# A change to a kernel

A Trainium2 kernel in raw Bass. Each change is traced through the code before it is run; then its result is given, and at the end why.

## The inputs

From the reference program:

~~~python
kernel_name = 'mk_perceiver_d1_seqx_r2_e9bed4'
~~~

The reference program's inputs, by name, type and shape:

~~~text
x: float32 [4, 128, 512]
ctx_1024: float32 [4, 2048, 512]
L0_xattn_Wq: float32 [512, 1024]
L0_xattn_bq: float32 [1024]
L0_xattn_Wk: float32 [512, 1024]
L0_xattn_bk: float32 [1024]
L0_xattn_Wv: float32 [512, 1024]
L0_xattn_bv: float32 [1024]
L0_xattn_Wo: float32 [1024, 512]
L0_xattn_bo: float32 [512]
L0_attn_head_mask: float32 [16]
L0_attn_qkv_w: float32 [1536, 512]
L0_attn_qkv_b: float32 [1536]
L0_attn_fc_w: float32 [512, 512]
L0_attn_fc_b: float32 [512]
L0_ffn_sim_matrix: float32 [512, 16]
L0_ffn_gates: float32 [16]
L0_ffn_q_proj: float32 [16, 512, 128]
L0_ffn_k_proj: float32 [16, 512, 128]
L0_ffn_v_proj: float32 [16, 512, 128]
L0_ffn_o_proj: float32 [16, 128, 512]
~~~

## The kernel

This version passes the check below. Parts that the changes do not touch are left out, as marked.

~~~python
import math
from collections import deque, namedtuple
from contextlib import ExitStack
import concourse.bass as bass
from concourse import mybir
F32 = mybir.dt.float32
F32R = mybir.dt.float32r
I32 = mybir.dt.int32
ALU = mybir.AluOpType
ACT = mybir.ActivationFunctionType
AX = mybir.AxisListType
P = 128
BANK = 512
EPS = 1e-5
STAGE_SLOTS = 4
class Shapes:
    def __init__(self, x, ctx, gates):
        self.NB, self.TQ, self.D = x.shape
        self.S = ctx.shape[1] * P
        self.C = self.D // P
        self.E = gates.shape[0]
        self.H, self.HD = 16, 64
        self.HW = self.H * self.HD
        self.NP = self.H // 2
        self.SB = self.S // BANK
        self.NC = self.S // P
        self.HALF = self.NP // 2
LN_STEPS = ("stats_done", "mv_done", "var_done", "std_done", "rstd_done", "xn_done")
def make_identity(nc, pool, ident, sem):
    nc.gpsimd.memset(ident[:], 0.0).then_inc(sem, 1)
    pool.wait_ge(sem, 1)
    nc.gpsimd.affine_select(out=ident[:], in_=ident[:], compare_op=ALU.not_equal, fill=1.0, base=0,
                            pattern=[[-1, P]], channel_multiplier=1).then_inc(sem, 1)
class Shared:
    def __init__(self, ctx, nc, Z):
        sb = lambda name, shape, dt=F32: ctx.enter_context(nc.sbuf_tensor(name, shape, dt))
        self.ident = sb("ident", [P, P])
        self.x2 = sb("x2", [P, Z.NB * Z.D])
        self.wv_at = nc.sbuf_base
        self.wv = sb("wv", [P, 2, Z.C, BANK], F32R)
        self.wk = sb("wk", [P, 2, 2, Z.C, P], F32R)
        self.stage = sb("stage", [P, STAGE_SLOTS, Z.D])
        self.gate = sb("gate", [P, 4, Z.E])
        self.stats, self.mv = sb("stats", [P, Z.NB * 6]), sb("mv", [P, Z.NB * 2])
def weight_parts(Z, M, item, raw):
    if item[0] == "wk":
        return raw.rearrange("p (k n) -> p k n", k=Z.C), M.wk[:, item[1] % 2, 0], M.wk[:, item[1] % 2, 1]
    return raw, M.wv[:, 0, item[2]], M.wv[:, 1, item[2]]
SELF_HD = 32
SELF_ORDER = (0, 1, 3, 2)
NEG = -3e38
NORM_EPS = 1e-12
EG = 4
Cross = namedtuple("Cross", "xs k_psum pv_done v_psum stats_done chunk_lo")
NO_BANK = ("ln", "lr", "gate", "gc", "const", "cs", "sr", "wt", "ee", "en")
TAIL_STEPS = {114: "lr0", 115: "lr1", 116: "lr2", 117: "lr3", 119: "lr4", 120: "gate", 121: "ln0 sx0", 122: "ln1", 123:
              "sx1", 124: "ln2", 125: "sx2", 131: "sk0", 133: "sq0 tq0", 134: "sv0 sq1 const tk0", 135: "sk1"}
TAIL = """sl00 sl01 sl02 tk1 sr00 sr01 sv1 tq1 sp00 sl03 sr02 sx3 sp01 sl10 sq3 sr03 sr10 sp02 sl11 sk3 sp03 sp10 tq3 tk3 cs sw0 sv3 sl12
sl13 sr11 sr12 sq2 wt0 sf0 sp11 sl30 sr13 sl31 sk2 sr30 sp12 sp13 sp30 sw1 sl32 sl33 sr31 sr32 sv2 tq2 sh0 sf1 sr33 sp31 tk2 wt1
sl20 sr20 sh1 sl21 sp32 sp33 sl22 sim sw3 wt2 gl0 sr21 sr22 gc0 y00 sf3 sl23 sp20 sp21 y01 sr23 y10 sp22 y11 sp23 sw2 sf2 y20
sh3 wt3 sh2 y21 gl1 gc1 y30 y31 y03 wt4 y02 y13 y12 y23 wt5 wt6 y22 y33 y32"""
def items_of(names):
    items = []
    for name in names.split():
        kind = name.rstrip("0123456789")
        items.append((kind,) + tuple(int(d) for d in name[len(kind):]))
    return items
class Plan:
    LAG_EXP, LAG_TURN, LAG_WEIGH = 5, 6, 8
    def __init__(self, Z):
        NB, NC, NP, SB, C = Z.NB, Z.NC, Z.NP, Z.SB, Z.C
        self.STEPS = NP * SB
        self.TOTAL = NB * self.STEPS
        self.LAST = self.TOTAL + 7
        self.HALVES = 2 * NB
        half = self.STEPS // 2
        self.products = {t: [] for t in range(self.LAST + 1)}
        for h in range(1, self.HALVES):
            for n in range(NC):
                self.products[half * h + (4 if n < 5 else 6 if n < 11 else 8)].append(("v", h, n))
        self.outs = []
        for b in range(NB):
            at = b * self.STEPS
            groups = [(at + 25, 0, 4), (at + 40, 4, 8)]
            if b == NB - 1:
                groups = [(at + 25, 0, 4), (at + 32, 4, 6), (at + 36, 6, 7), (at + 39, 7, 8)]
            for t, first, last in groups:
                self.products[t].append(("o", b, first, last))
        for t, names in TAIL_STEPS.items():
            self.products[t] = items_of(names) + self.products[t] if t == self.LAST else self.products[t] + items_of(names)
        self.outs = [x for t in self.products for x in self.products[t] if x[0] == "o"]
        self.rest = items_of(TAIL)
        self.rest += self.experts()
        self.first = []
        for j, chunks in enumerate(((0, 1, 2), (3, 4), (5,), (6, 7), (8,), (9, 10), (11,), (12, 13), (14,), (15,))):
            self.first += [("v", 0, n) for n in chunks]
            if j == 0:
                self.first.append(("x",))
            elif j <= NP:
                self.first.append(("q", j - 1))
        ring = [x for x in self.first if x[0] == "v"]
        banks, last = deque(range(3)), {}
        self.bank, self.earlier, self.nth, self.unit, counts = {}, {}, {}, {}, {}
        def place(x):
            if x[0] in NO_BANK or x in self.bank:
                return
            for y in [x[:2] + (r,) for r in range(4)] if x[0] == "sl" else [x]:
                place_one(y)
        at = {x: n for n, x in enumerate(self.rest)}
        def place_one(x):
            if x in at:
                banks.remove(soonest := min(banks, key=lambda bank: at.get(last[bank], -1)))
                banks.appendleft(soonest)
            bank = banks.popleft()
            banks.append(bank)
            self.bank[x], self.earlier[x], last[bank] = bank, last.get(bank), x
            counts[x[0]] = counts.get(x[0], 0) + 1
            self.nth[x] = counts[x[0]]
        for x in self.first:
            if x[0] == "v":
                place(x)
        for t in range(self.LAST + 1):
            if t % 2 == 0:
                for x in [("k", t), ("k", t + 1)] * (t < self.TOTAL) + self.products[t] + self.products[t + 1]:
                    place(x)
        banks.extend((3, 4, 5, 6, 7))
        last.update({3: ("t", 0), 4: ("t", 1), 5: ("t", 0), 6: ("t", 1), 7: ("a",)})
        for x in self.rest:
            place(x)
        units = [x for t in self.products for x in self.products[t] if x[0] == "sl"] + [x for x in self.rest if x[0] == "sl"]
        self.unit = {x[1:]: n for n, x in enumerate(units)}
        self.rank = {b: n for n, b in enumerate(SELF_ORDER)}
        self.y_last = {x[1]: self.nth[x] for x in self.rest if x[0] == "y"}
        outs = [x for x in self.rest if x[0] == "eo"]
        self.last_out = {x[2]: n for n, x in enumerate(outs)}
        self.same_rows = {x: [z for z in outs[:n] if z[2] == x[2]][-1] for n, x in enumerate(outs) if any(z[2] == x[2] for z in outs[:n])}
        work = [(2 - self.STEPS, ("ctx", 0, n)) for n in range(NC)]
        work += [(SB * i - 3, ("wk", i)) for i in range(2, NB * NP)]
        work += [(half * h - 6 + c, ("wv", h, c)) for h in range(1, self.HALVES) for c in range(C)]
        work += [(self.STEPS * b - 3 + n // 4 + n % 4 // 2, ("ctx", b, n)) for b in range(1, NB + 1) for n in range(NC)]
        work.sort(key=lambda w: (w[0], ("ctx", "wk", "wv").index(w[1][0]), w[1]))
        self.staged = [x for _, x in work]
        self.slot = {x: n % STAGE_SLOTS for n, x in enumerate(self.staged)}
        self.filled = {x: 16 * (n // STAGE_SLOTS + 1) for n, x in enumerate(self.staged)}
        self.weight_count, self.splits = {}, {t: [] for t in range(self.LAST + 1)}
        for t, x in work:
            if x[0] != "ctx":
                self.weight_count[x] = len(self.weight_count) + 1
            if t >= 0:
                self.splits[t].append(x)
        self.LAST_WEIGHT = len(self.weight_count)
        loads = [(work[max(n - STAGE_SLOTS, 0)][0], 0, n, x) for n, x in enumerate(self.staged)]
        loads += [(SB * i - 3, 1, i, ("q", i)) for i in range(2, NB * NP)]
        loads += [(half * k + (9 if k % 2 == 0 else 10), 2, k, ("wo", k)) for k in range(1, 2 * NB)]
        self.loads = [x for *_, x in sorted(loads[NC:])]
    def group(self, n):
        return SELF_ORDER[2 * n:2 * n + 2]
    def experts(self):
        rest = []
        follow = {(4, 0): [("wt", 7)], (5, 0): [("wt", 8)], (6, 0): [("wt", 9)], (7, 0): [("wt", 10)], (8, 0): [("wt", 11)],
                  (8, 1): [("eq", 0), ("eq", 1)], (8, 3): [("es",)], (9, 0): [("wt", 12)], (9, 1): [("ee",)], (9, 3): [("en",)],
                  (10, 0): [("wt", 13)], (10, 1): [("ep",)], (11, 0): [("wt", 14)],
                  (11, 1): [("ea", SELF_ORDER[0])], (11, 2): [("ea", SELF_ORDER[1])], (11, 3): [("ea", SELF_ORDER[2])]}
        for m in range(4, 12):
            for n, b in enumerate(SELF_ORDER):
                rest += [("y", m, b)] + follow.get((m, n), [])
        outs = [("eo", m, b, e) for m in range(12, 16) for pair in (SELF_ORDER[:2], SELF_ORDER[2:]) for e in range(EG) for b in pair]
        for n, x in enumerate(outs):
            rest += [x] + [("ea", SELF_ORDER[3])] * (n == 1) + [("wt", 15)] * (n == 2)
        return rest
PRE = [("wv", 0, c) for c in range(4)] + [("wk", 0), ("wk", 1)]
class Tail:
    KINDS = ("sx", "sq", "sk", "sv", "tq", "tk", "sl", "sp", "sw", "sf", "sh", "sim", "gl", "y", "eq", "es", "ep", "ea", "eo")
    def __init__(self, ctx, nc, Z, M, G, ps, W, kst_at, prob_at, wo_at, pT_at, v_at):
        self.nc, self.Z, self.M, self.G, self.ps, self.W = nc, Z, M, G, ps, W
        NB, C, D, E = Z.NB, Z.C, Z.D, Z.E
        KB = 1024
        at = lambda name, shape, where, dt=F32: nc.alloc_sbuf_tensor_at("t_" + name, shape, dt, offset=where)
        sb = lambda name, shape, dt=F32: ctx.enter_context(nc.sbuf_tensor("t_" + name, shape, dt))
        sem = lambda name: ctx.enter_context(nc.semaphore("t_" + name))
        self.H, self.HD, self.R = 16, SELF_HD, P // SELF_HD
        H, HD, R = self.H, self.HD, self.R
        wk_at, stage_at = M.wv_at + 16 * KB, M.wv_at + 24 * KB
        self.xn = sb("xn", [P, D])
        self.rstd, self.rstd2 = sb("rstd", [P, NB]), sb("rstd2", [P, NB])
        self.hm_b, self.hmT = sb("hm_b", [P, H]), sb("hmT", [P, R])
        self.hm2 = sb("hm2", [P, 2, R])
        self.negm, self.sums, self.rinv = sb("negm", [P, 4, R]), sb("sums", [P, 4, R]), sb("rinv", [P, 4, R])
        self.var, self.var2 = sb("var", [P, NB]), sb("var2", [P, NB])
        self.bits, self.near, self.minus = sb("bits", [P, E], I32), sb("near", [P, E]), sb("minus", [P, E])
        self.xT = at("xT", [P, 2, C, NB * P], M.wv_at, F32R)
        self.bias = at("bias", [P, 4, D], wk_at)
        self.hhi = at("hhi", [P, C, NB * P], stage_at, F32R)
        self.hlo = at("hlo", [P, C, NB * P], wo_at, F32R)
        self.qn, self.kn = at("qn", [P, D], kst_at), at("kn", [P, D], kst_at + 2 * KB)
        self.qT, self.kT = at("qT", [P, 2, R, P], kst_at + 4 * KB), at("kT", [P, 2, R, P], kst_at + 8 * KB)
        self.v, self.vb = at("v", [P, 2, H, HD], kst_at + 12 * KB), at("vb", [P, H, HD], kst_at + 16 * KB)
        self.prob = ([at(f"prob{n}", [P, R, P], kst_at + (18 + 2 * n) * KB) for n in range(4)]
                     + [at(f"prob{n}", [P, R, P], pT_at + 2 * (n - 4) * KB) for n in range(4, 6)])
        self.pT = at("pT", [P, 2 * R, R, P], prob_at + 16 * KB)
        self.ao = at("ao", [P, 2, C, P], pT_at + 4 * KB, F32R)
        self.xn2 = at("xn2", [P, D], pT_at + 8 * KB)
        self.g = at("g", [P, 16, NB, E], pT_at + 12 * KB)
        self.raw = at("raw", [P, 3, C, BANK], v_at)
        small = [v_at + 24 * KB]
        def part(name, shape, dt=F32):
            where, small[0] = small[0], small[0] + -(-4 * math.prod(shape[1:]) // 32) * 32
            return at(name, shape, where, dt)
        self.sm, self.sm_split, self.sq = part("sm", [P, C, E]), part("sm_split", [P, C, 2 * E], F32R), part("sq", [P, C, E])
        self.ones, self.cmask, self.rev = part("ones", [P, P]), part("cmask", [P, P]), part("rev", [P, E])
        self.square, self.norm, self.simn = part("square", [P, NB]), part("norm", [P, NB]), part("simn", [P, E])
        self.share = part("share", [P, NB])
        self.sims = part("sims", [P, E])
        self.lgs, self.lg0, self.lg = part("lgs", [P, NB, E]), part("lg0", [P, NB, E]), part("lg", [P, NB, E])
        self.g1, self.rw = part("g1", [P, 8, NB]), part("rw", [P, NB, E])
        self.mx, self.nmx = part("mx", [P, NB]), part("nmx", [P, NB])
        self.esums, self.erinv = part("esums", [P, NB]), part("erinv", [P, NB])
        assert small[0] <= v_at + 32 * KB
        self.acc = [at("acc0", [P, NB, EG, P], M.wv_at), at("acc1", [P, NB, EG, P], M.wv_at + 8 * KB),
                    at("acc2", [P, NB, EG, P], prob_at + 16 * KB)]
        self.qkv = at("qkv", [P, 3, NB, P], kst_at)
        self.eqT = at("eqT", [P, 2, NB * P], kst_at + 6 * KB)
        self.eprob, self.eprobT = at("eprob", [P, NB, P], kst_at + 10 * KB), at("eprobT", [P, NB, P], kst_at + 12 * KB)
        self.eao = at("eao", [P, 2, NB, P], kst_at + 14 * KB, F32R)
        self.psum = {k: sem(k + "_psum") for k in self.KINDS}
        self.out = {k: sem(k + "_out") for k in self.KINDS}
        self.hm_in, self.sim_in, self.bias_in, self.gate_in = sem("hm_in"), sem("sim_in"), sem("bias_in"), sem("gate_in")
        self.tile_in = [sem(f"tile_in{n}") for n in range(3)]
        self.stored = sem("stored")
        self.hm_done, self.gate_done, self.egate_done = sem("hm_done"), sem("gate_done"), sem("egate_done")
# ... lines 231 to 241 left out
    BY_POOL = (0, 1, 2, 13, 14, 15)
    def weight(self, m):
        block = slice(m % 4 * BANK, (m % 4 + 1) * BANK)
        return self.W[:, 0, :, block], self.W[:, 1, :, block]
    def weight_ready(self, eng, m):
        eng.wait_ge(self.whi_done, m + 1)
        if m in self.BY_POOL:
            eng.wait_ge(self.wlo_pool, self.BY_POOL.index(m) + 1)
        else:
            eng.wait_ge(self.wlo_dve, len([n for n in range(m) if n not in self.BY_POOL]) + 1)
    def tokens(self, b):
        return slice(b * P, (b + 1) * P)
    def bank(self, item):
        return self.ps[:, self.G.bank[item]]
    def sync(self, sp, X, projections, fc_b, qkv_b, out):
        G, NB = self.G, self.Z.NB
        sp.wait_ge(X.k_psum, G.TOTAL)
        for n in range(3):
            sp.dma_start(self.bias[:, n], qkv_b[n:n + 1].broadcast_to([P, self.Z.D])).then_inc(self.bias_in, 16)
        sp.dma_start(self.bias[:, 3], fc_b.rearrange("(a d) -> a d", a=1).broadcast_to([P, self.Z.D])).then_inc(self.bias_in, 16)
        sp.wait_ge(X.pv_done, 2 * G.TOTAL)
        for m in range(16):
            if m >= 3:
# ... lines 265 to 271 left out
    def pool_begin(self, pool, head_mask, head_maskT, gates):
        pool.dma_start(self.hm_b[:], head_mask.rearrange("(a d) -> a d", a=1).broadcast_to([P, self.H])).then_inc(self.hm_in, 16)
        pool.dma_start(self.hmT[:], head_maskT).then_inc(self.hm_in, 16)
        pool.dma_start(self.M.gate[:, 0], gates.rearrange("(a e) -> a e", a=1).broadcast_to([P, self.Z.E])).then_inc(self.gate_in, 16)
    def pool(self, pool, X, item, sim_matrix):
        nc, G, kind = self.nc, self.G, item[0]
# ... lines 278 to 291 left out
        elif kind == "sr":
# ... lines 293 to 295 left out
            nc.gpsimd.tensor_tensor(p[:], p[:], self.rinv[:, u % 4, :, None].broadcast_to([P, self.R, P]), ALU.mult
                                    ).then_inc(self.norm_done, 1)
        elif kind == "const":
            pool.wait_ge(X.pv_done, 2 * G.TOTAL)
            pool.dma_start(self.sm[:], sim_matrix.rearrange("(c p) e -> p c e", p=P)).then_inc(self.sim_in, 16)
            nc.gpsimd.memset(self.ones[:], 1.0).then_inc(self.const_done, 1)
# ... lines 302 to 312 left out
    def tensor(self, pe, X, item, bank_free):
        nc, G, Z, kind = self.nc, self.G, self.Z, item[0]
        if kind not in self.KINDS:
            return
        C, R, HD, W, E = Z.C, self.R, self.HD, self.W, Z.E
# ... lines 318 to 324 left out
        def passes(out, a, w, terms):
            for n, (i, j, c) in enumerate(terms):
                mm = nc.tensor.matmul(out, a(i, c), w(j, c), start=n == 0, stop=n == len(terms) - 1)
            return mm
        def turn(parts):
            for n, part in enumerate(parts):
                mm = nc.tensor.transpose(ps[:, n * P:(n + 1) * P], part, ident[:])
            return mm
# ... lines 333 to 421 left out
    def logits(self, pe, b, bank_free):
        G, R, HD = self.G, self.R, self.HD
# ... lines 424 to 435 left out
    def scalar(self, act, X, item):
        nc, G, Z, kind = self.nc, self.G, self.Z, item[0]
        C, R = Z.C, self.R
        nth = G.nth.get(item, 0)
        if kind == "sx":
            b = item[1]
            act.wait_ge(self.psum[kind], nth)
            if nth == 1:
                act.wait_ge(X.v_psum, Z.NC * G.HALVES)
            nc.scalar.copy(self.xT[:, 0, :, self.tokens(b)], self.bank(item).rearrange("p (c t) -> p c t", c=C)).then_inc(self.xhi_done, 1)
        elif kind == "tk":
# ... lines 447 to 467 left out
        elif kind == "sh":
            b = item[1]
            act.wait_ge(self.psum[kind], nth)
            nc.scalar.copy(self.hhi[:, :, self.tokens(b)], self.bank(item).rearrange("p (c t) -> p c t", c=C)).then_inc(self.hhi_done, 1)
        elif kind == "gate":
            act.wait_ge(self.gate_in, 16)
            nc.scalar.activation(self.M.gate[:, 1], self.M.gate[:, 0], ACT.Exp, scale=-1.0).then_inc(self.egate_done, 1)
        elif kind == "cs":
            act.wait_ge(self.sim_in, 16)
# ... lines 477 to 501 left out
    def step(self, dve, ins):
        self.steps += 1
        ins.then_inc(self.chain, 1)
        dve.wait_ge(self.chain, self.steps)
    def root(self, dve, x, y, part):
        V, E = self.nc.vector, x.shape[-1]
        bits, near, minus = self.bits[:, :E], self.near[:, :E], self.minus[:, :E]
        if part == 0:
            V.tensor_scalar(minus, x, -0.5, None, ALU.mult)
            self.step(dve, V.tensor_scalar(bits, x.bitcast(I32), 1, None, ALU.logical_shift_right))
            self.step(dve, V.tensor_scalar(y.bitcast(I32), bits, -1, 0x5F3759DF, ALU.mult, ALU.add))
        else:
            self.step(dve, V.tensor_tensor(near, y, y, ALU.mult))
            self.step(dve, V.tensor_tensor(near, near, minus, ALU.mult))
            self.step(dve, V.scalar_tensor_tensor(y, near, 1.5, y, ALU.add, ALU.mult))
    def vector(self, dve, X, item):
        nc, G, Z, M, kind = self.nc, self.G, self.Z, self.M, item[0]
        V, C, R, E, NB = nc.vector, Z.C, self.R, Z.E, Z.NB
# ... lines 520 to 532 left out
        elif kind == "lr":
            rows = slice(0, NB - 1)
            if item[1] == 0:
# ... lines 536 to 539 left out
                self.step(dve, V.tensor_scalar(self.var[:, rows], mv[:, rows, 1], EPS, None, ALU.add))
            else:
                self.root(dve, self.var[:, rows], self.rstd[:, rows], item[1] - 1)
        elif kind == "sx":
# ... lines 544 to 609 left out
        elif kind == "sh":
            b = item[1]
            dve.wait_ge(self.hhi_done, nth)
            V.tensor_tensor(self.hlo[:, :, self.tokens(b)], self.bank(item).rearrange("p (c t) -> p c t", c=C),
                            self.hhi[:, :, self.tokens(b)].bitcast(F32), ALU.subtract).then_inc(self.out[kind], 1)
        elif kind == "gate":
            dve.wait_ge(self.hm_in, 32)
            V.tensor_tensor(self.hm2[:, 0], self.hmT[:], self.hmT[:], ALU.mult).then_inc(self.hm_done, 1)
            dve.wait_ge(self.hm_done, 1)
            V.tensor_scalar(self.hm2[:, 1], self.hm2[:, 0], self.HD ** -0.5, None, ALU.mult).then_inc(self.hm_done, 1)
            dve.wait_ge(self.egate_done, 1)
            V.tensor_scalar(M.gate[:, 2], M.gate[:, 1], 1.0, None, ALU.add).then_inc(self.gate_done, 1)
            dve.wait_ge(self.gate_done, 1)
            V.reciprocal(M.gate[:, 3], M.gate[:, 2]).then_inc(self.gate_done, 1)
        elif kind == "cs":
            dve.wait_ge(self.sim_in, 16)
# ... lines 626 to 674 left out
    def gating(self, dve, item):
        V, NB, E, G = self.nc.vector, self.Z.NB, self.Z.E, self.G
# ... lines 677 to 701 left out
        dve.wait_ge(self.gate_done, 2)
        step(V.tensor_tensor(lg, lg0, self.M.gate[:, 3, None, :].broadcast_to([P, 2, E]), ALU.subtract))
        dve.wait_ge(self.const_done, 4)
        left, top = lg, []
# ... lines 706 to 724 left out
    def gating_end(self, dve, item):
        V = self.nc.vector
        ranks = slice(2 * item[1], 2 * item[1] + 2)
        g = lambda n: self.g[:, n, ranks]
        g1 = lambda n: self.g1[:, n, ranks]
        step = lambda ins: self.step(dve, ins)
        wide = lambda a: a[:, :, None].broadcast_to([P, 2, self.Z.E])
        dve.wait_ge(self.gexp_done, item[1] + 1)
        step(V.tensor_tensor(g(14), g(11), g(13), ALU.mult))
        step(V.tensor_reduce(g1(6), g(14), AX.X, ALU.add))
        step(V.reciprocal(g1(7), g1(6)))
        V.tensor_tensor(self.rw[:, ranks], g(14), wide(g1(7)), ALU.mult).then_inc(self.rw_done, 1)
    def use_product(self, dve, item):
        V, G, NB = self.nc.vector, self.G, self.Z.NB
# ... lines 739 to 746 left out
        for j in range(EG):
            e = eg * EG + j
            y, w = ps[:, j * P:(j + 1) * P], self.rw[:, k, e:e + 1]
            if eg == 0:
                ins = V.tensor_scalar(acc[:, b, j], y, w, None, ALU.mult)
            else:
                ins = V.scalar_tensor_tensor(acc[:, b, j], y, w, acc[:, b, j], ALU.mult, ALU.add)
            ins.then_inc(self.out["y"], 1)
# ... lines 755 to 760 left out
def layer(nc, Z, M, x, ctx_in, Wq, bq, Wk, bk, Wv, bv, Wo, bo, q_s, self_w, qkv_b, fc_b, head_mask, head_maskT, gates,
          sim_matrix, projections, out):
    NB, C, NP, S, SB, NC, D, HD, HALF, HW = Z.NB, Z.C, Z.NP, Z.S, Z.SB, Z.NC, Z.D, Z.HD, Z.HALF, Z.HW
    TOK = NB * P
    SCALE = HD ** -0.5
    ROUNDS = 2 * SB
    G = Plan(Z)
    TOTAL, LAST, STEPS = G.TOTAL, G.LAST, G.STEPS
    SCB, TB, OB = 3, 5, 7
    QBUFS = 2
    SLOTS = 6
    with ExitStack() as ctx:
        sb = lambda name, shape, dt=F32: ctx.enter_context(nc.sbuf_tensor("b_" + name, shape, dt))
        at = lambda name, shape, where, dt=F32: nc.alloc_sbuf_tensor_at("b_" + name, shape, dt, offset=where)
        sem = lambda name: ctx.enter_context(nc.semaphore("b_" + name))
        ps = ctx.enter_context(nc.psum_tensor("b_ps", [P, 8, BANK], F32))
# ... lines 777 to 780 left out
        V = sb("V", [P, NC, BANK])
# ... lines 782 to 833 left out
        def chunk_lo(eng, b, n):
            eng.wait_ge(clo_even, NC // 2 * b + n // 2 + 1)
            if n > 0:
                eng.wait_ge(clo_odd, NC // 2 * b + (n + 1) // 2)
        def outs_of(k):
            return [n for n, (_, b, first, _) in enumerate(G.outs) if 2 * b + first // HALF == k]
        def half_bank(t, half):
            return SCB + 2 * (t % 2) + half
        def weight_lo(eng, item):
            if item in PRE:
                eng.wait_ge(pre_lo, PRE.index(item) + 1)
            else:
                eng.wait_ge(wlo_done, G.weight_count[item])
        X = Cross(xs=xs, k_psum=k_psum, pv_done=pv_done, v_psum=v_psum, stats_done=stats_done, chunk_lo=chunk_lo)
        def part_free(eng, item):
            kind = item[0]
            if kind == "ctx":
                eng.wait_ge((clo_even, clo_odd)[item[2] % 2], NC // 2 * item[1] + item[2] // 2 + 1)
            else:
                eng.wait_ge(wlo_done, G.weight_count[item])
        @block.sync
        def _(sp):
            def load(item):
                n = G.staged.index(item)
                if n >= STAGE_SLOTS:
                    part_free(sp, G.staged[n - STAGE_SLOTS])
                slot = G.slot[item]
                src = {"ctx": lambda: ctx_in[item[1], item[2]] if item[1] < NB else self_w[item[2]], "wk": lambda: Wk[item[1] % NP],
                       "wv": lambda: Wv[item[1] % 2, :, item[2] * BANK:(item[2] + 1) * BANK]}[item[0]]()
                sp.dma_start(M.stage[:, slot], src).then_inc(filled[slot], 16)
            def load_q(i):
                b, j = divmod(i, NP)
                if b == 0:
                    sp.wait_ge(q_stored[j % QBUFS], 32 * (j // QBUFS + 1))
                if i >= 2:
                    sp.wait_ge(s_psum, 2 * SB * (i - 1))
                sp.dma_start(q[:, i % 2].bitcast(F32), q_s[:, j, :, b * P:(b + 1) * P].rearrange("l d t -> d l t")
                             ).then_inc(q_in[i % 2], 16)
# ... lines 872 to 881 left out
            for i in range(2):
                sp.dma_start(raw[C + i], Wk[i]).then_inc(pre_in[C + i], 16)
            for n in range(4, NC):
                load(("ctx", 0, n))
            sp.dma_start(bkT[:], bk.rearrange("(j p) -> p j", p=P), allow_slow_non_contiguous=True).then_inc(bias_in, 16)
# ... lines 887 to 891 left out
            for item in G.loads:
                if item[0] == "q":
                    load_q(item[1])
                elif item[0] == "wo":
                    k = item[1]
                    sp.wait_ge(o_psum, outs_of(k - 1)[-1] + 1)
                    sp.dma_start(wo[:], Wo[:, k % 2 * HALF:(k % 2 + 1) * HALF]).then_inc(wo_in, 16)
                else:
                    load(item)
            tail.sync(sp, X, projections, fc_b, qkv_b, out)
        @block.gpsimd
        def _(pool):
# ... lines 904 to 907 left out
            def chunk_rest(b, n):
                pool.wait_ge(chi_done, NC * b + n + 1)
                raw_chunk = M.stage[:, G.slot["ctx", b, n]].rearrange("p (c t) -> p c t", c=C)
                nc.gpsimd.tensor_tensor(ctxT[:, 1, :, n * P:(n + 1) * P], raw_chunk,
                                        ctxT[:, 0, :, n * P:(n + 1) * P].bitcast(F32), ALU.subtract).then_inc(clo_odd, 1)
            chunk_rest(0, 1)
            chunk_rest(0, 3)
            for j in range(NP):
                if 2 * j + 5 < NC:
                    chunk_rest(0, 2 * j + 5)
                pool.wait_ge(qlo_done, j + 1)
# ... lines 919 to 924 left out
            for t in range(LAST + 1):
                for item in G.splits[t]:
                    if item[0] == "ctx":
                        if item[2] % 2:
                            chunk_rest(item[1], item[2])
                    else:
                        pool.wait_ge(whi_done, G.weight_count[item])
                        source, hi, lo = weight_parts(Z, M, item, M.stage[:, G.slot[item]])
# ... lines 933 to 940 left out
        def _(pe):
            def bank_free(item):
# ... lines 943 to 948 left out
                elif kind == "v":
                    pe.wait_ge(v_out, NC * old[1] + old[2] + 1)
                elif kind == "o":
                    pe.wait_ge(o_out, G.outs.index(old) + 1)
                elif kind == "t":
                    pe.wait_ge((te_done, to_done)[old[1]], TOTAL)
                elif kind == "a":
                    pe.wait_ge(o_free, NB * NP)
                else:
                    pe.wait_ge(tail.out[kind], G.nth[old] * (EG if kind == "y" else 1))
            def value_chunk(item):
                _, h, n = item
                bank_free(item)
                if n == 0:
                    weight_lo(pe, ("wv", h, C - 1))
                if h == 0:
                    chunk_lo(pe, 0, n)
                terms = [(a, w, k) for a, w in ((0, 0), (0, 1), (1, 0)) for k in range(C)]
                for m, (a, w, k) in enumerate(terms):
                    mm = nc.tensor.matmul(ps[:, G.bank[item]], ctxT[:, a, k, n * P:(n + 1) * P], wv[:, w, k],
                                          start=m == 0, stop=m == len(terms) - 1)
                mm.then_inc(v_psum, 1)
            def out_product(item):
                _, b, first, last = item
                bank_free(item)
                pe.wait_ge(wo_in, 16 * (2 * b + first // HALF + 1))
                pe.wait_ge(attn_done, NP * b + last)
                for i in range(first, last):
                    mm = nc.tensor.matmul(ps[:, G.bank[item]], attnT[:, i], wo[:, i % HALF], start=i == first, stop=i == last - 1)
                mm.then_inc(o_psum, 1)
            def keys(t):
                b, s, i = t // STEPS, t % SB, t // SB
                bank_free(("k", t))
                if t % STEPS < SB:
                    chunk_lo(pe, b, SB * s + SB - 1)
                if s == 0:
                    weight_lo(pe, ("wk", i))
                terms = [(a, w, k) for a, w in ((0, 0), (1, 0), (0, 1)) for k in range(C)]
                for m, (a, w, k) in enumerate(terms):
                    mm = nc.tensor.matmul(ps[:, G.bank["k", t]], wk[:, i % 2, w, k], ctxT[:, a, k, s * BANK:(s + 1) * BANK],
                                          start=m == 0, stop=m == len(terms) - 1)
                mm.then_inc(k_psum, 1)
# ... lines 991 to 1008 left out
            def transpose_probs(w):
                i, s = divmod(w, SB)
                for half in range(2):
                    pe.wait_ge(exp_done, 2 * w + 2)
                    pe.wait_ge(s_out, min(2 * (w + G.LAG_TURN - 1) + half + 1, 2 * TOTAL))
                    if w >= 2:
                        pe.wait_ge((te_done, to_done)[half], w - 1)
                    for m in range(4):
                        c, h = 4 * s + 2 * half + m // 2, m % 2
                        mm = nc.tensor.transpose(ps[:, half_bank(w, half), m * P:(m + 1) * P], prob[:, i % 2, h, c * P:(c + 1) * P], ident[:])
                    mm.then_inc(t_psum, 1)
            def weigh(w):
                i, s = divmod(w, SB)
                for half in range(2):
# ... lines 1023 to 1029 left out
                    pe.wait_ge((te_done, to_done)[half], w + 1)
                    pe.wait_ge(v_out, NC * (i // HALF) + 4 * s + 2 * half + 2)
                    for m in range(4):
                        c, h = 4 * s + 2 * half + m // 2, m % 2
                        col = (i % HALF * 2 + h) * HD
                        mm = nc.tensor.matmul(ps[h * HD:(h + 1) * HD, OB, 0:P], V[:, c, col:col + HD], pT[:, (2 * w + half) % SLOTS, m],
                                              start=c == 0, stop=c == NC - 1)
                    mm.then_inc(pv_done, 1)
            pe.wait_ge(id_ready, 2)
            for item in G.first:
                if item[0] == "v":
                    value_chunk(item)
                elif item[0] == "x":
                    for b in range(NB):
# ... lines 1044 to 1048 left out
                        mm.then_inc(xT_psum, 1)
                else:
                    j = item[1]
                    if j == 0:
# ... lines 1053 to 1061 left out
            for t in range(0, LAST + 1, 2):
                w = t - G.LAG_TURN
                if t < TOTAL:
                    keys(t)
                    keys(t + 1)
                if 1 <= t <= TOTAL:
                    scores(t - 1)
                if t < TOTAL:
                    scores(t)
                if 0 <= w < TOTAL:
                    transpose_probs(w)
                if w >= 2:
                    weigh(w - 2)
                    weigh(w - 1)
                if 0 <= w < TOTAL:
                    transpose_probs(w + 1)
                for item in G.products[t] + G.products[t + 1]:
                    if item[0] == "v":
                        value_chunk(item)
                    elif item[0] == "o":
                        out_product(item)
                    else:
                        tail.tensor(pe, X, item, bank_free)
            for item in G.rest:
                tail.tensor(pe, X, item, bank_free)
        @block.scalar
        def _(act):
            def split_hi(item):
                slot = G.slot[item]
                act.wait_ge(filled[slot], G.filled[item])
                if item[0] == "ctx":
                    _, b, n = item
                    if b > 0:
                        act.wait_ge(k_psum, STEPS * b - SB + n // SB + 1)
                        act.wait_ge(v_psum, NC * (2 * b - 1) + n + 1)
                    nc.scalar.copy(ctxT[:, 0, :, n * P:(n + 1) * P], M.stage[:, slot].rearrange("p (c t) -> p c t", c=C)
                                   ).then_inc(chi_done, 1)
                    return
                if item[0] == "wk":
                    act.wait_ge(k_psum, SB * (item[1] - 1))
                else:
                    act.wait_ge(v_psum, NC * item[1])
                source, hi, _ = weight_parts(Z, M, item, M.stage[:, slot])
                nc.scalar.copy(hi, source).then_inc(whi_done, 1)
            def pre_split(n):
                act.wait_ge(pre_in[n], 16)
                source, hi, _ = weight_parts(Z, M, PRE[n], raw[n])
                nc.scalar.copy(hi, source).then_inc(pre_hi, 1)
            for n in range(C):
                pre_split(n)
            for n in range(3):
                split_hi(("ctx", 0, n))
            act.wait_ge(ln[2], 1)
            nc.scalar.activation(std[:], var[:], ACT.Sqrt).then_inc(ln[3], 1)
            split_hi(("ctx", 0, 3))
            act.wait_ge(bq_in, 16)
            for item in G.first:
                if item[0] == "x":
                    for n in range(C, len(PRE)):
                        pre_split(n)
                elif item[0] == "v" and item[2] + 4 < NC:
                    split_hi(("ctx", 0, item[2] + 4))
                elif item[0] == "q":
                    j = item[1]
                    act.wait_ge(q_psum, j + 1)
                    if j >= QBUFS:
                        act.wait_ge(q_stored[j % QBUFS], 32 * (j // QBUFS))
                    nc.scalar.activation(qhi[:, j % QBUFS], ps[:, SCB + j % 2, :TOK], ACT.Identity, bias=bqT[:, j:j + 1]
                                         ).then_inc(qhi_done, 1)
            act.wait_ge(bias_in, 32)
            for i in range(QBUFS):
                act.wait_ge(q_stored[i], 32 * (NP // QBUFS))
            def keys_hi(t):
                i = t // SB
                act.wait_ge(k_psum, t + 1)
                if t >= 2:
                    act.wait_ge(s_psum, 2 * (t - 1))
                nc.scalar.activation(kst[:, t % 2, 0], ps[:, G.bank["k", t]], ACT.Identity,
                                     bias=bkT[:, i % NP:i % NP + 1]).then_inc(khi_done, 1)
            def exponentials(e):
                i, s = divmod(e, SB)
                if s == 0:
                    act.wait_ge(negm_done, i + 1)
                    if i >= 2:
                        act.wait_ge(rinv_done, i - 1)
                for h in range(2):
                    p = prob[:, i % 2, h, s * BANK:(s + 1) * BANK]
                    nc.scalar.activation(p, p, ACT.Exp, bias=negm[:, i % 2, h:h + 1], scale=SCALE,
                                         accum_out=sums[:, i % 2, h, s:s + 1]).then_inc(exp_done, 1)
            def turned_even(w):
                act.wait_ge(t_psum, 2 * w + 1)
                if 2 * w >= SLOTS:
                    act.wait_ge(pv_done, 2 * w - SLOTS + 1)
                nc.scalar.copy(pT[:, 2 * w % SLOTS], ps[:, half_bank(w, 0)].rearrange("p (m t) -> p m t", m=4)).then_inc(te_done, 1)
            for t in range(0, LAST + 1, 2):
                w, e = t - G.LAG_TURN, t - G.LAG_EXP
                chunks = [[item for item in G.splits[n] if item[0] == "ctx"] for n in (t, t + 1)]
                if t < TOTAL:
                    keys_hi(t)
                if 0 <= e < TOTAL:
                    exponentials(e)
                for item in chunks[0]:
                    split_hi(item)
                if t < TOTAL:
                    keys_hi(t + 1)
                if 0 <= w < TOTAL:
                    turned_even(w)
                if 0 <= e + 1 < TOTAL:
                    exponentials(e + 1)
                for item in chunks[1]:
                    split_hi(item)
                if 0 <= w < TOTAL:
                    turned_even(w + 1)
                for item in G.splits[t] + G.splits[t + 1]:
                    if item[0] != "ctx":
                        split_hi(item)
                for item in G.products[t] + G.products[t + 1]:
                    tail.scalar(act, X, item)
            for item in G.rest:
                tail.scalar(act, X, item)
        @block.vector
        def _(dve):
            def chunk_rest(b, n):
                dve.wait_ge(chi_done, NC * b + n + 1)
                raw_chunk = M.stage[:, G.slot["ctx", b, n]].rearrange("p (c t) -> p c t", c=C)
                nc.vector.tensor_tensor(ctxT[:, 1, :, n * P:(n + 1) * P], raw_chunk,
                                        ctxT[:, 0, :, n * P:(n + 1) * P].bitcast(F32), ALU.subtract).then_inc(clo_even, 1)
            def pre_rest(n):
                dve.wait_ge(pre_hi, n + 1)
                source, hi, lo = weight_parts(Z, M, PRE[n], raw[n])
                nc.vector.tensor_tensor(lo, source, hi.bitcast(F32), ALU.subtract).then_inc(pre_lo, 1)
            def value_out(item):
                _, h, n = item
                dve.wait_ge(v_psum, NC * h + n + 1)
                if h > 0:
                    dve.wait_ge(pv_done, (HALF * h - 1) * ROUNDS + n // 2 + 1)
                nc.vector.tensor_copy(V[:, n], ps[:, G.bank[item]]).then_inc(v_out, 1)
            def residual(item):
                _, b, first, last = item
                at = G.outs.index(item)
                dve.wait_ge(o_psum, at + 1)
                if at > 0:
                    dve.wait_ge(o_out, at)
                nc.vector.tensor_tensor(xs[:, b], ps[:, G.bank[item]], xs[:, b], ALU.add).then_inc(o_out, 1)
                if last == NP:
                    dve.wait_ge(o_out, at + 1)
                    nc.vector.bn_stats(M.stats[:, b * 6:(b + 1) * 6], xs[:, b]).then_inc(stats_done, 1)
                    if b == NB - 1:
                        tail.vector(dve, X, ("ln", b))
            for n in range(C):
                pre_rest(n)
            chunk_rest(0, 0)
            for b in range(NB):
                dve.wait_ge(x_in[b], 16)
                nc.vector.bn_stats(stats[:, b], xs[:, b]).then_inc(ln[0], 1)
            for b in range(NB):
                dve.wait_ge(ln[0], b + 1)
                nc.vector.bn_aggr(mv[:, b], stats[:, b]).then_inc(ln[1], 1)
            dve.wait_ge(ln[1], NB)
            nc.vector.tensor_scalar(var[:], mv[:, :, 1], EPS, None, ALU.add).then_inc(ln[2], 1)
            chunk_rest(0, 2)
            dve.wait_ge(ln[3], 1)
            nc.vector.reciprocal(rstd[:], std[:]).then_inc(ln[4], 1)
            dve.wait_ge(ln[4], 1)
            for b in range(NB):
                nc.vector.tensor_scalar(xn[:, b], xs[:, b], mv[:, b, 0:1], rstd[:, b:b + 1],
                                        ALU.subtract, ALU.mult).then_inc(ln[5], 1)
            dve.wait_ge(bq_in, 16)
            for item in G.first:
                if item[0] == "v":
                    value_out(item)
                    if item[2] + 4 < NC and item[2] % 2 == 0:
                        chunk_rest(0, item[2] + 4)
                elif item[0] == "x":
                    for b in range(NB):
                        dve.wait_ge(xT_psum, b + 1)
                        nc.vector.tensor_copy(xnT[:, :, b * P:(b + 1) * P],
                                              ps[:, TB + b % 2].rearrange("p (c t) -> p c t", c=C)).then_inc(xT_done, 1)
                    for n in range(C, len(PRE)):
                        pre_rest(n)
                else:
                    j = item[1]
                    dve.wait_ge(qhi_done, j + 1)
                    nc.vector.scalar_tensor_tensor(qlo[:, j % QBUFS], ps[:, SCB + j % 2, :TOK], bqT[:, j:j + 1],
                                                   qhi[:, j % QBUFS].bitcast(F32), ALU.add, ALU.subtract).then_inc(qlo_done, 1)
            dve.wait_ge(bias_in, 32)
            for i in range(QBUFS):
                dve.wait_ge(q_stored[i], 32 * (NP // QBUFS))
            def keys_lo(t):
                i = t // SB
                dve.wait_ge(khi_done, t + 1)
                nc.vector.scalar_tensor_tensor(kst[:, t % 2, 1], ps[:, G.bank["k", t]],
                                               bkT[:, i % NP:i % NP + 1], kst[:, t % 2, 0].bitcast(F32),
                                               ALU.add, ALU.subtract).then_inc(klo_done, 1)
            def scores_out(e):
                i, s = divmod(e, SB)
                dve.wait_ge(s_psum, 2 * (e + 1))
                if i >= 2:
                    dve.wait_ge(t_psum, ROUNDS * (i - 2) + 2 * (s + 1))
                for h in range(2):
                    nc.vector.tensor_scalar(prob[:, i % 2, h, s * BANK:(s + 1) * BANK], ps[:, half_bank(e + 1, h)], 1.0, None,
                                            ALU.mult, ALU.max, accum_out=mx[:, i % 2, h, s:s + 1]).then_inc(s_out, 1)
                if s == SB - 1:
                    dve.wait_ge(s_out, 2 * (e + 1))
                    nc.vector.tensor_reduce(mt[:], mx[:, i % 2], AX.X, ALU.max).then_inc(mt_done, 1)
                    dve.wait_ge(mt_done, i + 1)
# ... lines 1268 to 1298 left out
            for t in range(0, LAST + 1, 2):
                w = t - G.LAG_TURN
                chunks = [[item for item in G.splits[n] if item[0] == "ctx" and item[2] % 2 == 0] for n in (t, t + 1)]
                if t < TOTAL:
                    keys_lo(t)
                for item in chunks[0]:
                    chunk_rest(item[1], item[2])
                if 1 <= t <= TOTAL:
                    scores_out(t - 1)
                if t < TOTAL:
                    scores_out(t)
                if 0 <= w < TOTAL:
                    turned_odd(w)
                if t < TOTAL:
                    keys_lo(t + 1)
                for item in chunks[1]:
                    chunk_rest(item[1], item[2])
                if 0 <= w < TOTAL:
                    turned_odd(w + 1)
                if w > 0 and w % SB == 0:
                    attention_out(w // SB - 1)
                for item in G.products[t] + G.products[t + 1]:
                    if item[0] == "v":
                        value_out(item)
                    elif item[0] == "o":
                        residual(item)
                    else:
                        tail.vector(dve, X, item)
            for item in G.rest:
                tail.vector(dve, X, item)
def laid_out(inputs):
    import numpy as np
    a = {name: np.asarray(value) for name, value in inputs.items()}
    x, ctx = a["x"], a["ctx_1024"]
    NB, _, D = x.shape
    S, C = ctx.shape[1], D // P
    HW = a["L0_xattn_Wq"].shape[1]
    E = a["L0_ffn_gates"].shape[0]
# ... lines 1337 to 1357 left out
def perceiver_layer(nc, out, x, ctx, Wq, bq, Wk, bk, Wv, bv, Wo, bo, head_mask, head_maskT, self_w, qkv_b, fc_b,
                    sim_matrix, gates, q_proj, k_proj, v_proj, o_proj):
    Z = Shapes(x, ctx, gates)
    scratch = lambda name, shape: nc.dram_tensor(name, shape, F32, kind="Internal").ap()
    q_s = scratch("q_s", [2, Z.NP, P, Z.NB * P])
    projections = (q_proj, k_proj, v_proj, o_proj)
    with ExitStack() as outer:
        M = Shared(outer, nc, Z)
        layer(nc, Z, M, x, ctx, Wq, bq, Wk, bk, Wv, bv, Wo, bo, q_s, self_w, qkv_b, fc_b, head_mask, head_maskT, gates,
              sim_matrix, projections, out)
def kernel(**inputs):
    import concourse.bacc as bacc
    from concourse.bass_utils import run_bass_kernel_spmd
    nc = bacc.Bacc("TRN2", target_bir_lowering=False, num_devices=1)
    arrays, args = {}, {}
    for name, a in laid_out(inputs).items():
        arrays[f"in_{name}"] = a
        args[name] = nc.dram_tensor(f"in_{name}", a.shape, mybir.dt.from_np(a.dtype), kind="ExternalInput").ap()
    out = nc.dram_tensor("out", inputs["x"].shape, F32, kind="ExternalOutput").ap()
    perceiver_layer(nc, out, **args)
    r = run_bass_kernel_spmd(nc, [arrays], core_ids=[0])
    return r.results[0]["out"]
~~~

## The check

Each version is built for the chip and then run in the instruction-level simulator with its race detector on. The run must end, and the outputs must be finite and agree with the reference within bounds. A version can fail by a data race, a semaphore race, a deadlock, NaN or inf, wrong values, a read of memory that it has not written, or a refusal by the build. The simulator fills memory that was never written with NaN and refuses most reads of bytes that still belong to an earlier tile.

## Change 1, to the kernel above

~~~diff
--- before.py
+++ after.py
@@ -53,8 +53,8 @@
 EG = 4
 Cross = namedtuple("Cross", "xs k_psum pv_done v_psum stats_done chunk_lo")
 NO_BANK = ("ln", "lr", "gate", "gc", "const", "cs", "sr", "wt", "ee", "en")
-TAIL_STEPS = {114: "lr0", 115: "lr1", 116: "lr2", 117: "lr3", 119: "lr4", 120: "gate", 121: "ln0 sx0", 122: "ln1", 123:
-              "sx1", 124: "ln2", 125: "sx2", 131: "sk0", 133: "sq0 tq0", 134: "sv0 sq1 const tk0", 135: "sk1"}
+TAIL_STEPS = {108: "lr0", 110: "lr1", 112: "lr2", 114: "lr3", 116: "lr4", 118: "gate ln0", 120: "sx0", 122: "ln1", 124:
+              "sx1", 126: "ln2", 128: "sx2", 131: "sk0", 133: "sq0 tq0", 134: "sv0 sq1 const tk0", 135: "sk1"}
 TAIL = """sl00 sl01 sl02 tk1 sr00 sr01 sv1 tq1 sp00 sl03 sr02 sx3 sp01 sl10 sq3 sr03 sr10 sp02 sl11 sk3 sp03 sp10 tq3 tk3 cs sw0 sv3 sl12
 sl13 sr11 sr12 sq2 wt0 sf0 sp11 sl30 sr13 sl31 sk2 sr30 sp12 sp13 sp30 sw1 sl32 sl33 sr31 sr32 sv2 tq2 sh0 sf1 sr33 sp31 tk2 wt1
 sl20 sr20 sh1 sl21 sp32 sp33 sl22 sim sw3 wt2 gl0 sr21 sr22 gc0 y00 sf3 sl23 sp20 sp21 y01 sr23 y10 sp22 y11 sp23 sw2 sf2 y20
@@ -137,7 +137,9 @@
         work = [(2 - self.STEPS, ("ctx", 0, n)) for n in range(NC)]
         work += [(SB * i - 3, ("wk", i)) for i in range(2, NB * NP)]
         work += [(half * h - 6 + c, ("wv", h, c)) for h in range(1, self.HALVES) for c in range(C)]
-        work += [(self.STEPS * b - 3 + n // 4 + n % 4 // 2, ("ctx", b, n)) for b in range(1, NB + 1) for n in range(NC)]
+        work += [(self.STEPS * b + (-3 if n < 6 else -2 if n < 9 else -1 if n < 12 else 0), ("ctx", b, n))
+                 for b in range(1, NB) for n in range(NC)]
+        work += [(self.TOTAL - 3 + n // 2, ("ctx", NB, n)) for n in range(NC)]
         work.sort(key=lambda w: (w[0], ("ctx", "wk", "wv").index(w[1][0]), w[1]))
         self.staged = [x for _, x in work]
         self.slot = {x: n % STAGE_SLOTS for n, x in enumerate(self.staged)}
~~~

### Trace

1. The diff, hunk by hunk.
   - `TAIL_STEPS`: the `lr` items move to steps 108–116, `gate ln0` to 118, `sx0` to 120, `sx1` to 124, `ln2` to 126 and `sx2` to 128. It touches the `products` lists, PSUM bank placement of `sx`, and `var`/`rstd`/`gate`.
   - `work`, ctx for b in 1..NB-1: chunks 0–5 are now at 32b-3, 6–8 at 32b-2, 9–11 at 32b-1 and 12–15 at 32b. It touches `staged`, `slot`, `filled`, `splits`, `loads` and the four stage slots.
   - `work`, ctx for b = NB (self weights): steps TOTAL-3+n//2, that is 125 to 132.

2. The constants. `SELF_ORDER` names four batches, so NB = 4. `self.first` names value chunks 0 to 15, so NC = 16, S = 2048, SB = 4. `H` = 16 gives NP = 8, hence STEPS = 32, TOTAL = 128, LAST = 135 and half = 16. `PRE` holds `wv` c 0..3, so C = 4.

3. Hunk 1, `lr0` at 108. It reads rows 0..2 of the statistics. The last `o` group of b = 2 is at 64+40 = 104, and `residual` issues `bn_stats` there when `last == NP`. Step 104 precedes 108 on the same Vector queue. The lines waiting on those statistics are left out (vector 520–532, 536–539). `gate` in 118 waits `hm_in` and `egate_done`; the ACT half of `gate` sits in the same product list, so both sides keep one order. `sx` waits in part are left out. Nothing printed fails here.

4. Hunk 2, dependencies of an early chunk. `split_hi` waits `k_psum >= STEPS*b - SB + n//SB + 1`. For b = 1, n = 5 that is 32-4+1+1 = 30, reached by `keys(29)`. PE issues `keys(28)` and `keys(29)` together in pair t = 28, and ACT reaches step 29's chunks after `keys_hi(29)`. The `v_psum` wait asks 16+n+1, met by the products of h = 1, which sit at steps 20 to 24. These waits are satisfiable.

5. Hunk 2, stage slots. Can six chunks in one step pass through four slots? The weights nearby are `half*h - 6 + c`: for h = 2, c = 0..3 they fall at 26, 27, 28, 29. `wk` falls at `SB*i - 3`, so i = 8 is at 29. Work at step 28 is only `("wv",2,2)`; call its position p. Step 29 sorts ctx first: ctx(1,0) to ctx(1,5) at p+1 to p+6, then `("wk",8)` at p+7 and `("wv",2,3)` at p+8.

6. The load side. `load` runs `part_free(sp, G.staged[n - STAGE_SLOTS])`. For ctx(1,3) at p+4 the predecessor is p = `("wv",2,2)`, so SP executes `eng.wait_ge(wlo_done, G.weight_count[item])` for that weight before the DMA that raises `filled[slot]`. Before the change step 29 held ctx 0 and 1 only, then `wk` at p+3 and `wv` c 3 at p+4.

7. Who raises `wlo_done` for `("wv",2,2)`? GpSimd treats weights with `pool.wait_ge(whi_done, G.weight_count[item])` first. `whi_done` comes from `nc.scalar.copy(hi, source).then_inc(whi_done, 1)` in ACT's `split_hi`. In the ACT loop of pair t = 28 the order is `chunks[0]`, `keys_hi(29)`, `turned_even(w)`, `exponentials(e + 1)`, then `for item in chunks[1]: split_hi(item)`, and only afterwards `for item in G.splits[t] + G.splits[t + 1]: if item[0] != "ctx": split_hi(item)`. So the weight of step 28 comes after all six chunks of step 29.

8. Running it: ACT splits ctx(1,0), (1,1), (1,2), whose slots came from p-3, p-2 and p-1, the latest being weights of steps 26 and 27 already handled in pair 26. Then ACT executes `act.wait_ge(filled[slot], G.filled[item])` for ctx(1,3). That needs SP's DMA, SP needs the weight's `wlo_done`, Pool needs `whi_done`, and that increment stands behind ACT's own wait. Could another increment satisfy it? `filled` is per slot with exact multiples of 16, and `whi_done` reaches that count only by that weight's copy. The cycle ACT → SP → Pool → ACT has no exit.

9. The old schedule on the same pair: ACT needed ctx 0 and 1 at p+1 and p+2, freed by p-3 and p-2, then `("wv",2,2)` at p, then the rest. No cycle there, so the fault belongs to this diff.

10. Hunk 3, NB = 4: at most two chunks a step, and step 125 carries only `ctx` work, since `wk` i stops at 31 (step 121) and `wv` h at 7. The pair 124/125 has no weight ahead of its chunks. That part holds on the printed lines.

11. Weighing: the slot cycle at pair 28 (b = 1) is met on every schedule and long before any tail item at 108 runs. The forecast is that ACT, SP and Pool stop for ever, a deadlock.

Verdict before the run: it deadlocks (chance of passing: 2 in 100).

### Result

The version deadlocked.

~~~text
DeadlockException: Deadlock detected!
simulate(): machine quiescent with 18 timeline(s) still parked — deadlock:
  core 0 I-11441: parked on SemWait { wait: SyncWait { sync_type: semaphore, id: 119, ant_name: Some("b_filled0"), wait_mode: sem_ge_imm, wait_value: Some(144), wait_reg: None }, receive_overhead_ns: 4 }
  core 0 I-13402: parked on SemWait { wait: SyncWait { sync_type: semaphore, id: 143, ant_name: Some("b_chi_done"), wait_mode: sem_ge_imm, wait_value: Some(21), wait_reg: None }, receive_overhead_ns: 7 }
  core 0 I-212: parked on SemWait { wait: SyncWait { sync_type: semaphore, id: 142, ant_name: Some("b_wlo_done"), wait_mode: sem_ge_imm, wait_value: Some(13), wait_reg: None }, receive_overhead_ns: 0 }
  core 0 I-2768: parked on SemWait { wait: SyncWait { sync_type: semaphore, id: 148, ant_name: Some("b_klo_done"), wait_mode: sem_ge_imm, wait_value: Some(31), wait_reg: None }, receive_overhead_ns: 12 }
  core 0 I-671: parked on SemWait { wait: SyncWait { sync_type: semaphore, id: 141, ant_name: Some("b_whi_done"), wait_mode: sem_ge_imm, wait_value: Some(13), wait_reg: None }, receive_overhead_ns: 35 }
[cut]
~~~

## Trying a fix

Step 8 found it: `b_filled0` 144 is ACT at ctx(1,3), staged position 32; `b_wlo_done` 13 is SP, `b_whi_done` 13 Pool, both on `("wv",2,2)`. After that weight only three step-29 chunks can use slots freed earlier, so `n < 3`.

~~~diff
--- before.py
+++ after.py
@@ -138,5 +138,5 @@
         work += [(SB * i - 3, ("wk", i)) for i in range(2, NB * NP)]
         work += [(half * h - 6 + c, ("wv", h, c)) for h in range(1, self.HALVES) for c in range(C)]
-        work += [(self.STEPS * b + (-3 if n < 6 else -2 if n < 9 else -1 if n < 12 else 0), ("ctx", b, n))
+        work += [(self.STEPS * b + (-3 if n < 3 else -2 if n < 9 else -1 if n < 12 else 0), ("ctx", b, n))
                  for b in range(1, NB) for n in range(NC)]
         work += [(self.TOTAL - 3 + n // 2, ("ctx", NB, n)) for n in range(NC)]
~~~

Chunks 0 to 2 take positions 29 to 31, freed by positions 25 to 27. Step 30 then holds chunks 3 to 8; its predecessors at 30 to 35 are pair-28 items or chunks 3 and 4, which Pool and Vector can finish before chunks 7 and 8. The same holds for b = 2 and 3. `k_psum` 31 for chunk 8 comes from `keys(30)`. The remaining risk is the earlier tail schedule, whose waits are partly left out. Chance of passing: 86 in 100.

The patched version passed the check.

The run confirms that this spacing ends the deadlock and that the earlier tail steps, with their left-out waits, pass; the patched version was not run on a chip. It cures the fault: the fourth chunk no longer waits in step 29 behind an unsplit weight. Chunks 3 to 5 return to step 30, as in the first kernel, so part of the change is given up. ACT's split order in its pair loop was another place to mend.

## Why change 1 failed

The deciding rule comes from the code: where a later load reuses an earlier item's slot, ACT must be able to split the earlier item before it waits for the later one. The waits are real semaphores on in-order queues, so a chip would hang too; the Trainium skill's page on debugging hangs lists unsatisfiable semaphore waits as a cause. The first kernel had the same ACT order, protected by putting two chunks in step 29.

The trace in hindsight. The forecast and its cause were right, and steps 6 to 8 decided it. One label is false: step 10 says "Hunk 3", but the diff has two hunks, and the self-weight line is in the second. Its step 121 for the last `wk` holds.

Step 3 rested partly on left-out waits of `lr` and `sx`. The patched version keeps those moves and passes the check, which settles that doubt for the simulator only. Step 10's schedule also stays in the patched version.

To carry over. When a change puts more items into a step of a staging ring, map each item to the one whose slot it reuses, and check that no consumer engine waits for the new item before it has handled the old one in its own issue order.
